# A change to a kernel

A Trainium2 kernel in Tile for eight cores. Each change is traced through the code before it is run; then its result is given, and at the end why.

## The inputs

From the reference program:

~~~python
kernel_name = 'mk_adj_ffn_d1_adj_r2_e0c368'
~~~

The reference program's inputs, by name, type and shape, before any split over the cores:

~~~text
x: bfloat16 [128, 64, 128]
adj: bfloat16 [64, 64]
L0_gnn_W1: bfloat16 [256, 128]
L0_gnn_b1: bfloat16 [256]
L0_gnn_g1: bfloat16 [256]
L0_gnn_be1: bfloat16 [256]
L0_gnn_W2: bfloat16 [128, 256]
L0_gnn_b2: bfloat16 [128]
L0_gnn_g2: bfloat16 [128]
L0_gnn_be2: bfloat16 [128]
L0_ffn_router_w: bfloat16 [8, 128]
L0_ffn_w1: bfloat16 [8, 341, 128]
L0_ffn_w2: bfloat16 [8, 128, 341]
L0_ffn_w3: bfloat16 [8, 341, 128]
~~~

## The kernel

This version passes the check below.

~~~python
import concourse.bass as bass
import concourse.tile as tile
from concourse import mybir
from concourse.libnrt import PhysicalAddress, fabric_of
from concourse.replica_groups import get_dma_mask_from_physical, logical_to_physical_core_id
BF = mybir.dt.bfloat16
F32 = mybir.dt.float32
AF = mybir.ActivationFunctionType
ALU = mybir.AluOpType
AX = mybir.AxisListType
ET = mybir.EngineType
EPS = 1e-5
TOK = 1024
NT = 8
E, H, C = 8, 341, 128
T, Q = 11, 31
NG = 2
KP = 124
NCH = NG * T
def input_shard_spec():
    return {"x": (("core_a", "core_b", "hbm"), None, None)}
def kernel(tc, ins, outs):
    nc = tc.nc
    with (
        tc.sbuf_pool(name="const", bufs=1) as cp,
        tc.sbuf_pool(name="act", bufs=4) as wp,
        tc.psum_pool(name="ps", bufs=1) as pp,
        tc.manual_schedule(engines={ET.PE, ET.Activation, ET.DVE, ET.Pool, ET.SP}),
    ):
        body(tc, nc, ins, outs[0], cp, wp, pp)
def body(tc, nc, ins, out, cp, wp, pp):
    V, S, G, PE = nc.vector, nc.scalar, nc.gpsimd, nc.tensor
    group = [list(range(8))]
    def sb(shape, dt, name, pool=cp, **kw):
        return pool.tile(shape, dt, name=name, **kw)
    def psum(name, tag, dt):
        return pp.tile([128, 512 if dt is F32 else 1024], dt, name=name, tag=tag, bufs={"g": 6, "w": 1, "d": 1}[tag])
    def psg(name, dt=F32):
        return psum(name, "g", dt)
    def psw(name, dt=F32):
        return psum(name, "w", dt)
    def psd(name, dt=F32):
        return psum(name, "d", dt)
    x_tok = sb([128, NT, C], BF, "x_tok")
    a2 = sb([128, 64], BF, "a2")
    xr = ins["x"].rearrange("b n c -> (b n) c").rearrange("(t p) c -> p t c", p=128)
    w1n = sb([128, 2, 128], BF, "w1n")
    w2n = sb([128, 256], BF, "w2n")
    rwn = sb([8, 128], BF, "rwn")
    bn = sb([128, 6], BF, "bn")
    nat = {nm: sb([KP, NG, T * C], BF, nm + "nat") for nm in ("w1", "w3")}
    nat["w2"] = sb([C, E, H], BF, "w2nat")
    for t in (0, 2):
        nc.sync.dma_start(out=x_tok[:, t:t + 2, :], in_=xr[:, t:t + 2, :])
    for b in range(2):
        nc.sync.dma_start(out=a2[64 * b:64 * b + 64, :], in_=ins["adj"][:, :])
    for t in (4, 6):
        nc.sync.dma_start(out=x_tok[:, t:t + 2, :], in_=xr[:, t:t + 2, :])
    nc.sync.dma_start(out=w1n[:], in_=ins["L0_gnn_W1"].rearrange("(j p) c -> p j c", p=128))
    nc.sync.dma_start(out=w2n[:], in_=ins["L0_gnn_W2"][:, :])
    nc.sync.dma_start(out=rwn[:], in_=ins["L0_ffn_router_w"][:, :])
    for nm in ("w1", "w3"):
        nc.sync.dma_start(
            out=nat[nm][:],
            in_=ins["L0_ffn_" + nm].rearrange("e h c -> (e h c)").rearrange("(g p f) -> p g f", g=NG, p=KP))
    nc.sync.dma_start(out=nat["w2"][:], in_=ins["L0_ffn_w2"].rearrange("e c h -> c e h"))
    rank = nc.sync.partition_id()
    epsc = sb([128, 1], F32, "epsc")
    V.memset(epsc[:], EPS)
    warm = sb([128, 1], F32, "warm")
    S.activation(warm[:], epsc[:], AF.Sqrt)
    ones_f = sb([128, 128], F32, "ones_f")
    id_f = sb([128, 128], F32, "id_f")
    a32 = sb([128, 128], F32, "a32")
    mhalf = sb([128, 4], F32, "mhalf")
    V.memset(mhalf[:], -0.5)
    G.memset(ones_f[:], 1.0)
    G.affine_select(out=id_f[:], in_=ones_f[:], compare_op=ALU.is_equal, fill=0.0, base=0,
                    pattern=[[-1, 128]], channel_multiplier=1)
    G.memset(a32[:], 0.0)
    G.dma_start(out=bn[:, 0:2], in_=ins["L0_gnn_g1"].rearrange("(j p) -> p j", p=128))
    G.dma_start(out=bn[:, 2:4], in_=ins["L0_gnn_be1"].rearrange("(j p) -> p j", p=128))
    jmat = sb([128, 1], BF, "jmat")
    V.memset(jmat[:], 1.0 / C)
    ident = sb([128, 128], BF, "ident")
    V.tensor_copy(ident[:], id_f[:])
    offd = sb([128, 128], F32, "offd")
    V.tensor_scalar(offd[:], id_f[:], -1.0, 1.0, ALU.mult, ALU.add)
    cmat = sb([128, 128], BF, "cmat")
    V.tensor_scalar(cmat[:], id_f[:], -1.0 / C, None, ALU.add)
    def keep_warm(ps, n):
        for _ in range(n):
            PE.matmul(ps[:, 0:128], lhsT=ident[:], rhs=ident[:], start=True, stop=True)
    idle0 = psd("idle0")
    keep_warm(idle0, 28)
    for b in (slice(0, 64), slice(64, 128)):
        G.tensor_tensor(a32[b, b], a2[b, :], id_f[b, b], ALU.add)
    dg = psg("dg")
    PE.matmul(dg[:, 0:1], lhsT=a32[:], rhs=ones_f[:, 0:1], start=True, stop=True)
    st = sb([128, NT, 6], F32, "st")
    mv = sb([128, NT, 2], F32, "mv")
    rstd = sb([128, NT], F32, "rstd")
    nmr = sb([128, NT], F32, "nmr")
    xh = sb([128, NT, C], BF, "xh")
    def ln_stats(t):
        V.bn_stats(st[:, t, :], x_tok[:, t, :])
    def ln_aggr(t):
        V.bn_aggr(mv[:, t, :], st[:, t, :])
    def ln_sqrt(hf):
        sl = slice(4 * hf, 4 * hf + 4)
        S.activation(rstd[:, sl], mv[:, sl, 1], AF.Sqrt, bias=epsc[:, 0:1], scale=1.0)
    def ln_rec(hf):
        sl = slice(4 * hf, 4 * hf + 4)
        V.reciprocal(rstd[:, sl], rstd[:, sl])
        V.scalar_tensor_tensor(nmr[:, sl], mv[:, sl, 0], -1.0, rstd[:, sl], ALU.mult, ALU.mult)
    def ln_apply(t, eng):
        if eng is S:
            S.activation(xh[:, t, :], x_tok[:, t, :], AF.Identity, bias=nmr[:, t:t + 1], scale=rstd[:, t:t + 1])
        else:
            eng.tensor_scalar(xh[:, t, :], x_tok[:, t, :], mv[:, t, 0:1], rstd[:, t:t + 1], ALU.subtract, ALU.mult)
    junk = sb([128, 128], F32, "junk")
    rsum = sb([128, 1], F32, "rsum")
    dinv = sb([128, 1], F32, "dinv")
    ahs = sb([128, 128], F32, "ahs")
    ahT = sb([128, 128], BF, "ahT")
    for t in range(4):
        ln_stats(t)
    for t in range(4):
        ln_aggr(t)
    ln_sqrt(0)
    V.scalar_tensor_tensor(junk[:], a32[:], 1.0, offd[:], ALU.mult, ALU.mult, accum_out=rsum[:])
    S.activation(dinv[:], dg[:, 0:1], AF.Sqrt, bias=rsum[:, 0:1], scale=1.0)
    ln_stats(4)
    ln_rec(0)
    V.reciprocal(dinv[:], dinv[:])
    ln_apply(1, G)
    ln_apply(2, S)
    ln_apply(3, S)
    V.tensor_scalar(ahs[:], a32[:], dinv[:, 0:1], None, ALU.mult)
    ln_apply(0, V)
    ln_stats(5)
    ahT_ps = psw("ahT_ps")
    wt_ps = psg("wt_ps", BF)
    xT_ps = psd("xT_ps", BF)
    for t in range(4):
        PE.transpose(xT_ps[:, t * 128:(t + 1) * 128], x_tok[:, t, :], ident[:])
    for j in range(2):
        PE.transpose(wt_ps[:, j * 128:(j + 1) * 128], w1n[:, j, :], ident[:])
    for j in range(2):
        PE.transpose(wt_ps[:, 256 + j * 128:256 + (j + 1) * 128], w2n[:, j * 128:(j + 1) * 128], ident[:])
    PE.transpose(wt_ps[:, 512:520], rwn[:], ident[0:8, 0:8])
    PE.transpose(ahT_ps[:, 0:128], ahs[:], id_f[:])
    for t in range(4, 8):
        PE.transpose(xT_ps[:, t * 128:(t + 1) * 128], x_tok[:, t, :], ident[:])
    keep_warm(psg("idle1"), 5)
    V.tensor_scalar(ahT[:], ahT_ps[:, 0:128], dinv[:, 0:1], None, ALU.mult)
    ln_stats(6)
    ln_stats(7)
    for t in range(4, 8):
        ln_aggr(t)
    ln_sqrt(1)
    w12T = sb([128, 520], BF, "w12T")
    S.copy(w12T[:], wt_ps[:, 0:520])
    ln_rec(1)
    ln_apply(4, G)
    for t in range(5, 8):
        ln_apply(t, V)
    G.dma_start(out=bn[:, 4:5], in_=ins["L0_gnn_g2"].rearrange("(j p) -> p j", p=128))
    G.dma_start(out=bn[:, 5:6], in_=ins["L0_gnn_be2"].rearrange("(j p) -> p j", p=128))
    aggT = sb([128, TOK], BF, "aggT")
    h_ps = [[None, None], [None, None]]
    st1 = sb([128, 2, 2, 6], F32, "st1")
    for nh in range(2):
        sl = slice(nh * 512, (nh + 1) * 512)
        ag = psg(f"ag{nh}")
        for t in range(4):
            PE.matmul(ag[:, t * 128:(t + 1) * 128], lhsT=xh[:, nh * 4 + t, :], rhs=ahT[:], start=True, stop=True)
        S.copy(aggT[:, sl], ag[:])
        for j in range(2):
            p = psg(f"h{j}{nh}")
            PE.matmul(p[:], lhsT=w12T[:, j * 128:(j + 1) * 128], rhs=aggT[:, sl], start=True, stop=True)
            V.bn_stats(st1[:, j, nh, :], p[:])
            h_ps[j][nh] = p
    xT = sb([128, 2, 512], BF, "xT")
    def reorder(eng, dst, src, **kw):
        d = dst.rearrange("c (a b p) -> c a p b", a=2, b=2)
        s = src.rearrange("c (a p b) -> c a p b", a=2, b=2)
        if kw:
            eng.activation(d, s, AF.Identity, **kw)
        else:
            eng.copy(d, s)
    wT = {"w1": sb([128, NCH, KP], BF, "w1T"), "w3": sb([128, NCH, KP], BF, "w3T"), "w2": sb([KP, NCH, C], BF, "w2T")}
    def wtrans(nm, j0, ps):
        n = min(8, NCH - j0)
        w, rows = (C, KP) if nm == "w2" else (KP, 128)
        for i in range(n):
            g, t = divmod(j0 + i, T)
            if nm == "w2":
                PE.transpose(ps[0:KP, i * w:(i + 1) * w], w2p[:, j0 + i, :, :].rearrange("c e q -> c (e q)"), ident[:])
            else:
                PE.transpose(ps[:, i * w:(i + 1) * w], nat[nm][:, g, t * C:(t + 1) * C], ident[0:KP, 0:KP])
        def evac(eng, a=0, b=n):
            d = wT[nm][:, j0 + a:j0 + b, :].rearrange("p a b -> p (a b)")
            (S.copy if eng is S else V.tensor_copy)(d, ps[0:rows, a * w:b * w])
        return evac
    def exchange(src, n, name):
        rcv = sb([128, 8, n], F32, name)
        with tc.collective(replica_groups=group, shared_outs=[rcv[:]], sems=1, stream=name) as cc:
            inc = cc.remote_dma_broadcast_einops(rcv[:], src, remote_sem=cc.sems[0], repeat="R p f -> S p R f")
            cc.wait_inc(cc.sems[0], inc, acquire=[rcv[:]])
        return rcv
    for hf in range(2):
        reorder(S, xT[:, hf, :], xT_ps[:, hf * 512:(hf + 1) * 512])
    rwc_ps = psw("rwc_ps")
    PE.matmul(rwc_ps[:, 0:8], lhsT=cmat[:], rhs=w12T[:, 512:520], start=True, stop=True)
    rwf = sb([128, 8], F32, "rwf")
    rwb = sb([128, 2, 8], BF, "rwb")
    r1 = exchange(st1[:].rearrange("p a b c -> p (a b c)"), 24, "bn1")
    V.tensor_copy(rwf[:], rwc_ps[:, 0:8])
    sel = sb([32, 32, Q], BF, "sel")
    G.tensor_copy(sel[:], id_f[0:32, 0:32].unsqueeze(2).to_broadcast([32, 32, Q]))
    wtrans("w1", 0, psg("tp0", BF))(S)
    ev = wtrans("w1", 16, psd("tp2", BF))
    ev1 = wtrans("w1", 8, psw("tp1", BF))
    ev1(S)
    ev(V)
    ev3 = [wtrans("w3", 0, psd("tp3", BF)), wtrans("w3", 16, psg("tp5", BF)), wtrans("w3", 8, psw("tp4", BF))]
    keep_warm(psg("idle3"), 8)
    V.tensor_copy(rwb[:, 0, :], rwf[:])
    bnf = sb([128, 6], F32, "bnf")
    V.tensor_copy(bnf[:], bn[:])
    V.tensor_tensor(rwb[:, 1, :], rwf[:], rwb[:, 0, :], ALU.subtract)
    w2p = sb([C, NCH, 4, Q], BF, "w2p")
    for g in range(NG):
        G.tensor_copy(w2p[:, g * T:(g + 1) * T, :, :],
                      nat["w2"][:, 4 * g:4 * g + 4, :].rearrange("c e (q t) -> c t e q", t=T))
    mv1 = sb([128, 2, 2], F32, "mv1")
    s1 = sb([128, 2], F32, "s1")
    nm1 = sb([128, 1], F32, "nm1")
    sh1 = sb([128, 1], F32, "sh1")
    nsh1 = sb([128, 1], F32, "nsh1")
    for j in range(2):
        V.bn_aggr(mv1[:, j, :], r1[:, :, 12 * j:12 * j + 12])
    S.activation(s1[:], mv1[:, :, 1], AF.Sqrt, bias=epsc[:, 0:1], scale=1.0)
    V.tensor_scalar(nm1[:], mv1[:, 0, 0:1], -1.0, None, ALU.mult)
    V.reciprocal(s1[:], s1[:])
    V.tensor_tensor(s1[:], s1[:], bnf[:, 0:2], ALU.mult)
    V.scalar_tensor_tensor(nsh1[:], mv1[:, 1, 0:1], s1[:, 1:2], bnf[:, 3:4], ALU.mult, ALU.subtract)
    S.activation(sh1[:], nm1[:], AF.Identity, bias=bnf[:, 2:3], scale=s1[:, 0:1])
    u = sb([128, 2, TOK], BF, "u")
    for nh in range(2):
        sl = slice(nh * 512, (nh + 1) * 512)
        S.activation(u[:, 0, sl], h_ps[0][nh][:], AF.Relu, bias=sh1[:, 0:1], scale=s1[:, 0:1])
        V.tensor_scalar(u[:, 1, sl], h_ps[1][nh][:], s1[:, 1:2], nsh1[:, 0:1], ALU.mult, ALU.max)
    ob = sb([128, 2, 512], BF, "ob")
    st2 = sb([128, 2, 6], F32, "st2")
    mvl = sb([128, 2], F32, "mvl")
    nml = sb([128, 1], F32, "nml")
    o_ps = []
    for nh in range(2):
        p = psg(f"o{nh}")
        for j in range(2):
            PE.matmul(p[:], lhsT=w12T[:, 256 + j * 128:256 + (j + 1) * 128],
                      rhs=u[:, j, nh * 512:(nh + 1) * 512], start=(j == 0), stop=(j == 1))
        V.bn_stats(st2[:, nh, :], p[:])
        o_ps.append(p)
    r2 = exchange(st2[:].rearrange("p a b -> p (a b)"), 12, "bn2")
    ev3[2](S)
    ev3[0](S)
    xc = []
    for hf in range(2):
        p = psg(f"xc{hf}")
        PE.matmul(p[:], lhsT=cmat[:], rhs=xT[:, hf, :], start=True, stop=False)
        xc.append(p)
    lg = psd("lg")
    def logits(src, w, start):
        for i in range(8):
            for k in range(2):
                PE.matmul(lg[:, i * 8:(i + 1) * 8], lhsT=src[:, i // 4, (i % 4) * 128:(i % 4 + 1) * 128],
                          rhs=w[:, k, :], start=start and i == 0 and k == 0, stop=False, skip_group_check=True)
    logits(xT, rwb, True)
    V.bn_aggr(mvl[:], st2[:].rearrange("p a b -> p (a b)"))
    V.tensor_scalar(nml[:], mvl[:, 0:1], -1.0, None, ALU.mult)
    reorder(S, ob[:, 0, :], o_ps[0][:], bias=nml[:, 0:1], scale=1.0)
    ev3[1](V)
    mv2 = sb([128, 2], F32, "mv2")
    s2 = sb([128, 1], F32, "s2")
    dm = sb([128, 1], F32, "dm")
    t2 = sb([128, 1], F32, "t2")
    t2b = sb([128, 1], BF, "t2b")
    cms = sb([128, 128], BF, "cms")
    ct2 = sb([128, 1], F32, "ct2")
    rsf = sb([128, 8], F32, "rsf")
    rsb = sb([128, 2, 8], BF, "rsb")
    V.bn_aggr(mv2[:], r2[:].rearrange("p a b -> p (a b)"))
    S.activation(s2[:], mv2[:, 1:2], AF.Sqrt, bias=epsc[:, 0:1], scale=1.0)
    reorder(S, ob[:, 1, :], o_ps[1][:], bias=nml[:, 0:1], scale=1.0)
    V.tensor_tensor(dm[:], mvl[:, 0:1], mv2[:, 0:1], ALU.subtract)
    V.reciprocal(s2[:], s2[:])
    V.tensor_tensor(s2[:], s2[:], bnf[:, 4:5], ALU.mult)
    V.tensor_scalar(cms[:], cmat[:], s2[:, 0:1], None, ALU.mult)
    V.scalar_tensor_tensor(t2b[:], dm[:], s2[:, 0:1], bnf[:, 5:6], ALU.mult, ALU.add)
    G.tensor_scalar(rsf[:], rwf[:], s2[:, 0:1], None, ALU.mult)
    G.tensor_copy(rsb[:, 0, :], rsf[:])
    G.tensor_tensor(rsb[:, 1, :], rsf[:], rsb[:, 0, :], ALU.subtract)
    V.scalar_tensor_tensor(t2[:], dm[:], s2[:, 0:1], bnf[:, 5:6], ALU.mult, ALU.add)
    ct_ps = psg("ct_ps")
    ev2 = wtrans("w2", 0, psg("tpw20", BF))
    idle2 = psw("idle2")
    keep_warm(idle2, 6)
    PE.matmul(xc[0][:], lhsT=cms[:], rhs=ob[:, 0, :], start=False, stop=True)
    PE.matmul(ct_ps[:, 0:1], lhsT=cmat[:], rhs=t2b[:], start=True, stop=True)
    PE.matmul(xc[1][:], lhsT=cms[:], rhs=ob[:, 1, :], start=False, stop=True)
    V.tensor_copy(ct2[:], ct_ps[:, 0:1])
    ev2(V, 0, 4)
    logits(ob, rsb, False)
    PE.matmul(lg[:, 0:64].rearrange("p (t e) -> p t e", e=8), lhsT=t2b[:, 0:1].to_broadcast([128, 128]),
              rhs=rwb[:, 0:1, :].to_broadcast([128, 8, 8]), start=False, stop=True, skip_group_check=True)
    keep_warm(idle2, 8)
    sq = [sb([128, 512], BF, f"sq{hf}") for hf in range(2)]
    xcs = [sb([128, 512], F32, f"xcs{hf}") for hf in range(2)]
    rs = sb([128, 4], F32, "rs")
    rr = sb([128, 8], F32, "rr")
    rb = sb([128, 8], BF, "rb")
    xhT = sb([128, 2, 512], BF, "xhT")
    vr = [None, None]
    rB = [None, None]
    def ln2_var(hf):
        vr[hf] = psg("vr0") if hf == 0 else psw("vr1")
        for t in range(4):
            PE.matmul(vr[hf][:, t:t + 1], lhsT=sq[hf][:, t * 128:(t + 1) * 128], rhs=jmat[:], start=True, stop=True)
    def ln2_bcast(hf):
        rB[hf] = psg("rB0") if hf == 0 else psw("rB1")
        for t in range(4):
            PE.matmul(rB[hf][:, t * 128:(t + 1) * 128], lhsT=rb[:, 4 * hf + t:4 * hf + t + 1].to_broadcast([128, 128]),
                      rhs=ident[:], start=True, stop=True)
    def ln2_out(hf):
        V.tensor_tensor(xhT[:, hf, :], rB[hf][:], xcs[hf][:], ALU.mult)
    dd, m8, d, th, den, ex, mk, em, em2 = ([sb([128, 4, 8], F32, f"{n}{h}") for h in range(2)]
                                       for n in ("dd", "m8", "d", "th", "den", "ex", "mk", "em", "em2"))
    gt = [sb([128, 4, 8], BF, f"gt{h}") for h in range(2)]
    s12 = [sb([128, 4, 1], F32, f"s12{h}") for h in range(2)]
    gtT = [sb([32, 128], BF, f"gtT{h}") for h in range(2)]
    gB = sb([KP, 2, NG, 512], BF, "gB")
    bc = lambda a: a.to_broadcast([128, 4, 8])
    def gates_max(h):
        l = lg[:, 32 * h:32 * h + 32].rearrange("p (t e) -> p t e", e=8)
        for t in range(4):
            V.max(m8[h][:, t, :], l[:, t, :])
        V.tensor_tensor(dd[h][:], l, bc(m8[h][:, :, 0:1]), ALU.subtract)
    def gates_mask(h):
        l = lg[:, 32 * h:32 * h + 32].rearrange("p (t e) -> p t e", e=8)
        V.tensor_tensor(mk[h][:], l, bc(m8[h][:, :, 1:2]), ALU.is_ge)
    def gates_a(h):
        V.tensor_tensor(d[h][:], dd[h][:], bc(rr[:, 4 * h:4 * h + 4].unsqueeze(2)), ALU.mult)
        S.activation(th[h][:], d[h][:], AF.Tanh, bias=zb[:, 0:1], scale=0.5)
    def gates_b(h):
        V.tensor_scalar(den[h][:], th[h][:], -1.0, 1.0, ALU.mult, ALU.add)
        V.reciprocal(den[h][:], den[h][:])
        V.scalar_tensor_tensor(ex[h][:], th[h][:], 1.0, den[h][:], ALU.add, ALU.mult)
        V.scalar_tensor_tensor(em2[h][:], mk[h][:], 1e-9, ex[h][:], ALU.add, ALU.mult)
        V.tensor_tensor(em[h][:], ex[h][:], mk[h][:], ALU.mult)
        V.tensor_reduce(s12[h][:, :, 0], em2[h][:], AX.X, ALU.add)
        V.reciprocal(s12[h][:], s12[h][:])
        V.tensor_tensor(gt[h][:], em[h][:], bc(s12[h][:]), ALU.mult)
    def gates_t(h):
        tp = psw(f"gtT_ps{h}", BF)
        PE.transpose(tp[0:32, 0:128], gt[h][:].rearrange("p t e -> p (t e)"), ident[:])
        V.tensor_copy(gtT[h][:], tp[0:32, 0:128])
    def gates_c(h, g, eng):
        gp = psg(f"gp{h}{g}")
        for t in range(4):
            k = t * 8 + 4 * g
            PE.matmul(gp[0:KP, t * 128:(t + 1) * 128], lhsT=sel[:, k:k + 4, :].rearrange("p a b -> p (a b)"),
                      rhs=gtT[h][:], start=True, stop=True)
        (S.copy if eng is S else V.tensor_copy)(gB[:, h, g, :], gp[0:KP, :])
        return gp
    zb = sb([128, 1], F32, "zb")
    vs = sb([128, 4], F32, "vs")
    x1T = sb([128, 2, 512], BF, "x1T")
    def resid(hf):
        G.tensor_scalar(x1T[:, hf, :], ob[:, hf, :], s2[:, 0:1], t2[:, 0:1], ALU.mult, ALU.add)
        G.tensor_tensor(x1T[:, hf, :], x1T[:, hf, :], xT[:, hf, :], ALU.add)
    y = {}
    vv, hg = {}, {}
    seq = [(hf, j) for hf in range(2) for j in range(NCH)]
    NB = 14
    def up(hf, j, copy):
        p1 = psg(f"p1_{hf}_{j}")
        PE.matmul(p1[0:KP, :], lhsT=wT["w1"][:, j, :], rhs=xhT[:, hf, :], start=True, stop=True)
        p3 = psg(f"p3_{hf}_{j}")
        PE.matmul(p3[0:KP, :], lhsT=wT["w3"][:, j, :], rhs=xhT[:, hf, :], start=True, stop=True)
        s = sb([KP, 512], BF, "s", wp, bufs=6)
        h3 = sb([KP, 512], BF, "h3", wp, bufs=6) if copy else p3
        v = sb([KP, 512], BF, "v", wp, bufs=NB)
        def act():
            S.activation(s[:], p1[0:KP, :], AF.Silu)
            if copy:
                S.copy(h3[:], p3[0:KP, :])
        def fin(c=slice(0, 512)):
            V.tensor_tensor(v[:, c], h3[0:KP, c], s[:, c], ALU.mult)
            vv[hf, j] = v
        return act, fin
    def gate(i, c=slice(0, 512)):
        hf, j = seq[i]
        if c.start == 0:
            hg[hf, j] = sb([KP, 512], BF, "hgt", wp, bufs=NCH + 4)
        eng = V if i % 5 in (1, 3) or i == 0 or i >= 2 * NCH - 3 else G
        eng.tensor_tensor(hg[hf, j][:, c], gB[:, hf, j // T, c], vv[hf, j][:, c], ALU.mult)
    ybank = lambda hf, t: (y[hf][t // 2 if hf else 0], (t % 2 if hf else t) * 128)
    def down(hf, j, t):
        b, o = ybank(hf, t)
        PE.matmul(b[:, o:o + 128], lhsT=hg[hf, j][:, t * 128:(t + 1) * 128], rhs=wT["w2"][:, j, :],
                  start=(j == 0 and o == 0), stop=False, skip_group_check=True)
    def down_x(hf, t):
        b, o = ybank(hf, t)
        PE.matmul(b[:, o:o + 128], lhsT=x1T[:, hf, t * 128:(t + 1) * 128], rhs=ident[:],
                  start=False, stop=True, skip_group_check=True)
    yo = [sb([128, 512], BF, f"yo{hf}") for hf in range(2)]
    gath = sb([128, 8, 2, 512], BF, "gath")
    rank0 = lambda arm: arm.logical - arm.logical % 8
    orow = out.rearrange("b n c -> (b n) c").rearrange("(r h a p b) c -> h a p r (b c)", r=8, h=2, a=2, b=2)
    def evac(hf, a0, a1):
        S.copy(yo[hf][:, a0 * 256:a1 * 256], y[hf][a0][:, 0:(a1 - a0) * 256])
    def send(cc, pieces):
        for arm in tc.SwitchCoreId([ET.Pool], n=128):
            r = arm.logical % 8
            dst = PhysicalAddress.from_phys(logical_to_physical_core_id(rank0(arm)))
            for k, hf, a0, a1 in pieces:
                cs = slice(a0 * 256, a1 * 256)
                g = gath[:, :, hf, cs]
                if r == 0:
                    if k == 0:
                        cc.wait_entry_barrier(synchronizes=[gath[:]])
                    cc.wait_inc(cc.sems[k], sum(
                        get_dma_mask_from_physical(logical_to_physical_core_id(arm.logical + q),
                                                   arm.pa.phys).bit_count() for q in range(1, 8)), acquire=[g])
                else:
                    cc.remote_dma(g[:, r, :], yo[hf][:, cs], remote_sem=cc.sems[k], pid=dst.pnc, routing_id=dst.rid,
                                  dma_engine_mask=get_dma_mask_from_physical(arm.pa.phys, dst.phys))
        pairs = [(hf, a, slice(a * 256, (a + 1) * 256)) for _, hf, a0, a1 in pieces for a in range(a0, a1)]
        with tc.If(rank == 0):
            for hf, a, ca in pairs:
                nc.sync.dma_start(out=orow[hf, a][:, 0:1, :], in_=yo[hf][:, ca].unsqueeze(1))
            for hf, a, ca in pairs:
                nc.sync.dma_start(out=orow[hf, a][:, 1:8, :], in_=gath[:, 1:8, hf, ca])
    def moe(cc):
        done, fin_prev = 0, None
        down_n = [0, 0]
        def downs(i, lag, a):
            if i - lag < down_n[a]:
                return
            h, k = seq[down_n[a]]
            down_n[a] += 1
            if k == 0 and h == 0 and a == 0:
                y[0] = [psd("y0")]
            if k == 0 and h == 1 and a == 0:
                y[1] = [psw("y1a"), psd("y1b")]
            for t in (2 * a, 2 * a + 1):
                down(h, k, t)
        for i, (hf, j) in enumerate(seq):
            copy = i in (0, 2, 4) or (5 < i < 18 and i % 2 == 0) or (i >= 18 and i % 3 == 0)
            act, fin = up(hf, j, copy)
            if i == 3:
                gates_c(0, 0, S)
            act()
            if i == 0:
                ln2_var(1)
                gates_b(0)
                V.tensor_scalar(vs[:], vr[1][:, 0:4], EPS, None, ALU.add)
                G.tensor_tensor(rr[:, 4:8], vs[:], mhalf[:], ALU.pow)
                G.tensor_copy(rb[:, 4:8], rr[:, 4:8])
                resid(1)
            if i == 2:
                gates_t(0)
            if i == 2 * NCH - 1:
                gate(done)
                done += 1
            if fin_prev:
                fin_prev()
            fin_prev = fin
            if i == 3:
                gate(0)
                done = 1
                gates_max(1)
                gates_mask(1)
            if i == 4:
                ev2(S, 4, 8)
            if i == 5:
                gates_a(1)
            if i == 7:
                gates_c(0, 1, S)
                ln2_bcast(1)
            if i == 8:
                ln2_out(1)
            if i == 10:
                gates_b(1)
            if i == 11:
                wtrans("w2", 8, psw("tpw21", BF))(S)
            if i == 13:
                wtrans("w2", 16, psw("tpw22", BF))(S)
            if i == 16:
                gates_t(1)
            if i in (18, 19):
                gates_c(1, i - 18, S)
            while i >= 4 and done < min(i - 1, 2 * i - 5):
                gate(done)
                done += 1
            if i >= 5:
                lag = min(8, 5 + (i - 5) // 3)
                downs(i, lag, 0)
                downs(i, lag if i < NCH + 8 else NCH, 1)
                if i == NCH + 7:
                    for t in range(4):
                        down_x(0, t)
                    evac(0, 0, 2)
                    send(cc, [(0, 0, 0, 2)])
        for c in (slice(0, 256), slice(256, 512)):
            fin_prev(c)
            for i in range(done, 2 * NCH):
                gate(i, c)
        while down_n[0] < 2 * NCH:
            downs(99, 0, 0)
            if down_n[0] < 2 * NCH:
                downs(99, 0, 1)
        for a in range(2):
            while down_n[a] < 2 * NCH:
                downs(99, 0, a)
            down_x(1, 2 * a)
            down_x(1, 2 * a + 1)
            evac(1, a, a + 1)
        send(cc, [(1, 1, 0, 1), (2, 1, 1, 2)])
    S.activation(sq[0][:], xc[0][:], AF.Square, bias=ct2[:, 0:1], scale=1.0)
    S.activation(xcs[1][:], xc[1][:], AF.Identity, bias=ct2[:, 0:1], scale=1.0)
    gates_max(0)
    V.tensor_scalar(xcs[0][:], xc[0][:], ct2[:, 0:1], None, ALU.add)
    ln2_var(0)
    S.activation(rs[:], vr[0][:, 0:4], AF.Sqrt, bias=epsc[:, 0:1], scale=1.0)
    S.activation(zb[:], rs[:, 3:4], AF.Silu, scale=0.0)
    with nc.allow_low_precision("scale of a bf16 activation"):
        V.reciprocal(rb[:, 0:4], rs[:])
    keep_warm(idle2, 8)
    ln2_bcast(0)
    keep_warm(idle2, 8)
    V.reciprocal(rr[:, 0:4], rs[:])
    gates_a(0)
    ln2_out(0)
    gates_mask(0)
    resid(0)
    S.activation(sq[1][:], xcs[1][:], AF.Square)
    with tc.collective(replica_groups=group, shared_outs=[gath[:]], sems=3, stream="out") as cc:
        moe(cc)
~~~

## The check

Each version is built for the chip and then run in the instruction-level simulator with its race detector on. The run must end, and the outputs must be finite and agree with the reference within bounds. A version can fail by a data race, a semaphore race, a deadlock, NaN or inf, wrong values, a read of memory that it has not written, or a refusal by the build. The simulator fills memory that was never written with NaN and refuses most reads of bytes that still belong to an earlier tile. Tile gives a tile its slot at its first write; tiles of one tag take their slots in the order in which the code first writes them, while other ready work may be reordered; a deadlock over slots is found when the kernel is built.

## Change 1, to the kernel above

~~~diff
--- before.py
+++ after.py
@@ -52,8 +52,8 @@
     nat["w2"] = sb([C, E, H], BF, "w2nat")
     for t in (0, 2):
         nc.sync.dma_start(out=x_tok[:, t:t + 2, :], in_=xr[:, t:t + 2, :])
-    for b in range(2):
-        nc.sync.dma_start(out=a2[64 * b:64 * b + 64, :], in_=ins["adj"][:, :])
+    G.dma_start(out=a2[:],
+                in_=ins["adj"][:, :].unsqueeze(0).to_broadcast([2, 64, 64]))
     for t in (4, 6):
         nc.sync.dma_start(out=x_tok[:, t:t + 2, :], in_=xr[:, t:t + 2, :])
     nc.sync.dma_start(out=w1n[:], in_=ins["L0_gnn_W1"].rearrange("(j p) c -> p j c", p=128))
@@ -139,6 +139,7 @@
     V.tensor_scalar(ahs[:], a32[:], dinv[:, 0:1], None, ALU.mult)
     ln_apply(0, V)
     ln_stats(5)
+    ln_stats(6)
     ahT_ps = psw("ahT_ps")
     wt_ps = psg("wt_ps", BF)
     xT_ps = psd("xT_ps", BF)
@@ -154,13 +155,12 @@
         PE.transpose(xT_ps[:, t * 128:(t + 1) * 128], x_tok[:, t, :], ident[:])
     keep_warm(psg("idle1"), 5)
     V.tensor_scalar(ahT[:], ahT_ps[:, 0:128], dinv[:, 0:1], None, ALU.mult)
-    ln_stats(6)
     ln_stats(7)
     for t in range(4, 8):
         ln_aggr(t)
-    ln_sqrt(1)
     w12T = sb([128, 520], BF, "w12T")
     S.copy(w12T[:], wt_ps[:, 0:520])
+    ln_sqrt(1)
     ln_rec(1)
     ln_apply(4, G)
     for t in range(5, 8):
~~~

### Trace

1. The diff, hunk by hunk.
 - Hunk 1 replaces two SP loads of `a2` (64 partitions each) with one Pool load of `a2[:]`, `[128, 64]`, from a `[2, 64, 64]` broadcast of `adj`.
 - Hunk 2 adds `ln_stats(6)` after `ln_stats(5)`. It reads `x_tok[:, 6, :]` and writes `st[:, 6, :]`.
 - Hunk 3 removes the later `ln_stats(6)` and moves `ln_sqrt(1)` behind `S.copy(w12T[:], wt_ps[:, 0:520])`. It touches `mv`, `rstd`, `wt_ps` and tag "g" indirectly.

2. Bytes of the new DMA. `ins["adj"][:, :]` is `[64, 64]`; `unsqueeze(0)` makes `[1, 64, 64]`, and the broadcast makes `[2, 64, 64]` with step 0 in the leading dim. Flattened order is copy 0 rows 0 to 63, then copy 1 rows 0 to 63. The destination walks partition 0 to 127, 64 elements each: 8192 elements on both sides. Partition 5 receives row 5; partition 64 receives copy 1 row 0; partition 127 receives row 63. The old loop put the same rows at `64 * b`. The contents agree.

3. Is the access pattern legal for a DMA? The repeated element is on the source. The Trainium skill's DMA page says each destination element is to be named once and that a source may repeat. The SBUF side steps partitions in dim 0 only, so the mis-addressing of later partition steps does not arise. The slowest dims are 128 and 2, so few engines take part (at most 2 by the usual rule), which costs time only. The old SP copy could not cast, so the dtypes already agree; a Pool DMA is allowed to copy plainly.

4. Does the builder accept `[128, 64]` against `[2, 64, 64]`? The ranks differ while the element counts agree. Elsewhere the code matches ranks, as in `yo[hf][:, ca].unsqueeze(1)` against `orow[hf, a][:, 0:1, :]`. No printed line shows a copy with unequal shapes, and no stated check forbids it. This remains an unsettled risk rather than a finding.

5. Is `a2` ready for its reader? The reader is `G.tensor_tensor(a32[b, b], a2[b, :], id_f[b, b], ALU.add)`, once for partitions 0 to 63 and once for 64 to 127. Being on the issuing queue does not by itself prove that the data landed, but Tile tracks the write of `a2[:]` and places a wait on the DMA's completion. Both reads lie inside the one written range.

6. Pool neighbours. The DMA now precedes `G.memset(ones_f[:], 1.0)`, `affine_select`, `G.memset(a32[:], 0.0)` and two `bn` loads. It needs nothing from another engine, so it cannot hold the queue in a cycle. SP loses two issues and keeps the `x_tok`, weight and `rank` order.

7. The moved `ln_stats(6)`. `x_tok[:, 6:8, :]` is loaded by SP with `t = 6` long before; SP waits on no compute there. The VectorE order becomes `ahs`, apply 0, stats 5, stats 6, then `ahT`, stats 7, aggr 4 to 7. Each index 4, 5, 6, 7 is still produced once before `ln_aggr`. Could VectorE stalled on that load block PE? Only for time, since the load completes regardless. `ahT_ps` needs `ahs`, which precedes stats 6.

8. The moved `ln_sqrt(1)`. ScalarE now runs the copy of `wt_ps`, then Sqrt of `mv[:, 4:8, 1]`. The copy waits for PE transposes of `w1n`, `w2n` and `rwn`. Those sit behind `xT_ps` transposes 0 to 3, which need only `x_tok` and `ident`. None needs `rstd[:, 4:8]`. VectorE then reaches `ln_rec(1)` and waits for Sqrt; the chain is PE to ScalarE to VectorE with no way back. `ln_rec(1)` still follows `ln_sqrt(1)` in program order, so the reciprocal reads the new root.

9. PSUM slots. The tag "g" first writes keep their order: `dg`, `wt_ps`, `idle1`, `ag0`, and so on. The release of `wt_ps` now comes earlier on ScalarE. Tags "w" and "d" are untouched, and no tile is added. The xh consumers of `ag1` still wait for `ln_apply(4, G)` and VectorE applies 5 to 7, all after `ln_rec(1)`.

10. Weighing. The moves close by data dependence, and the rows loaded match. The riskiest new access is the Pool broadcast into `a2[:]`; it closes on content through equal element counts in flattened order and on timing through the tracked wait before `a32`. The unequal ranks leave some chance of a build refusal, but no line shows one. The forecast is a pass.

Verdict before the run: it passes the check (chance of passing: 70 in 100).

### Result

The version passed the check.

## Why change 1 passed

A near version read memory that it had not written, or went out of bounds:

~~~text
concourse.bass_interp.WorkerFailure: Worker process crashed during simulation: 1 (exit code 1), 2 (exit code 1), 3 (exit code 1), 4 (exit code 1), 5 (exit code 1), 6 (exit code 1), 7 (exit code 1), 8 (exit code 1)
Worker 1 raised ValueError: a2_106: access pattern [[4096, 2], [1, 4096]] at element offset 0, with 2-byte elements, spans bytes [0, 8192) of each partition, counted from the tensor's first byte there, but the tensor's bytes there are [0, 128). On trn2 a run past the end does not wrap into the next partition: it lands on whatever is allocated after the tensor in the same one. Keep the access inside the tensor, or allocate one tensor that covers the whole range
[cut]
~~~

From that version to this one:

~~~diff
--- before.py
+++ after.py
@@ -53,5 +53,5 @@
     for t in (0, 2):
         nc.sync.dma_start(out=x_tok[:, t:t + 2, :], in_=xr[:, t:t + 2, :])
-    G.dma_start(out=a2[:].rearrange("(b p) c -> b p c", b=2),
+    G.dma_start(out=a2[:],
                 in_=ins["adj"][:, :].unsqueeze(0).to_broadcast([2, 64, 64]))
     for t in (4, 6):
~~~

The place most easily broken is the SBUF side of the new Pool load. The source is `ins["adj"][:, :].unsqueeze(0).to_broadcast([2, 64, 64])`, three-dimensional, and the tempting match for it is a destination of the same rank. The near version wrote `a2[:].rearrange("(b p) c -> b p c", b=2)`. That leaves dim 0 with only the 2 blocks and moves the 64 partitions of each block into a later dim.

The message shows the result: `[[4096, 2], [1, 4096]]`, spanning bytes [0, 8192) of a partition where the tensor owns [0, 128). 128 bytes is 64 bf16 elements; 8192 bytes is 64 such rows.

This version writes `out=a2[:]`, whose dim 0 is the 128 partitions, each with its 64 elements. The 2 × 64 × 64 source elements fill 128 × 64 in order, so partitions 0 to 63 and 64 to 127 each get rows 0 to 63 of `adj`. The unequal ranks were accepted, as the pass shows.

The rule that decides is in the message and on the Trainium skill's DMA page: an SBUF-side pattern takes its partition from dim 0 only, and later steps run inside that partition's row. The reader `G.tensor_tensor(a32[b, b], a2[b, :], id_f[b, b], ALU.add)` waits on the tracked write.

The trace in hindsight. The forecast was right. Steps 2 and 3 decided it: the row order on both sides, and a destination that steps partitions in dim 0 only, which is the very point on which the near version failed.



Step 4 left open whether a `[128, 64]` destination may take a `[2, 64, 64]` source; that rested on builder behaviour not printed, and the pass settles that it is accepted. Step 3's "at most 2 by the usual rule" concerns engines used and was not run on a chip. Steps 7 and 8 rightly close the moved `ln_stats(6)` and `ln_sqrt(1)`: both keep their inputs' producers ahead of them.

To carry over. When separate partition-block loads are merged into one broadcast DMA, check that the SBUF side keeps every partition in dim 0; put the block structure on the DRAM source, and count that the flattened order still gives each partition its row.
